# A change to a kernel

A Trainium2 kernel in raw Bass. Each change is traced through the code before it is run; then its result is given, and at the end why.

## The inputs

From the reference program:

~~~python
kernel_name = 'mk_cond_seq_d2_seqx_r4_4821d2'
~~~

The reference program's inputs, by name, type and shape:

~~~text
x: float32 [8, 512, 256]
cond_256: float32 [8, 64]
L0_cond_norm_w: float32 [256, 64]
L0_cond_up_w: float32 [2048, 256]
L0_cond_down_w: float32 [256, 1024]
L1_cond_attn_gamma_w: float32 [256, 64]
L1_cond_attn_beta_w: float32 [256, 64]
L1_cond_W_q: float32 [256, 256]
L1_cond_W_k: float32 [256, 256]
L1_cond_W_v: float32 [256, 256]
L1_cond_W_o: float32 [256, 256]
L1_cond_attn_alpha_w: float32 [256, 64]
L1_cond_ffn_gamma_w: float32 [256, 64]
L1_cond_ffn_beta_w: float32 [256, 64]
L1_cond_gate_w: float32 [1024, 256]
L1_cond_hidden_w: float32 [1024, 256]
L1_cond_out_w: float32 [256, 1024]
L1_cond_out_b: float32 [256]
L1_cond_ffn_alpha_w: float32 [256, 64]
~~~

## The kernel

This version passes the check below. Parts that the changes do not touch are left out, as marked.

~~~python
import concourse.bass as bass
from concourse import mybir
from contextlib import ExitStack
def cond_seq_kernel(nc, x_tok, xT, condT, vec_wT, up_wT, down_wT, wqT, wkT, wvT, woT, gate_wT, hidden_wT,
                    out_wT, out_b, out):
    f32 = mybir.dt.float32
    f32r = mybir.dt.float32r
    bf16 = mybir.dt.bfloat16
    ALU = mybir.AluOpType
    ACT = mybir.ActivationFunctionType
    AX = mybir.AxisListType
    P = 128
# ... lines 13 to 15 left out
    KD = D // P
    S = xT.shape[0] * P // B
    T = S // P
    FF = down_wT.shape[0]
    KF = FF // P
    NH = gate_wT.shape[1] // P
    HD = 16
    G = 4
    J = 4
    GP = G // 2
    W = 512
    EPS = 1e-6
    ROUND = 1.5 * 2.0 ** 23
    QMAX = 127.0
# ... lines 30 to 32 left out
    ctx = ExitStack()
    with ctx:
        def sb(stack, name, shape, dt=f32, side="left"):
            return stack.enter_context(nc.sbuf_tensor(name, shape, dt, side=side))
# ... lines 37 to 51 left out
        gate_w = [sb(ctx, f"gate_w{i}", [P, KD, NH * P], f32r) for i in range(2)]
        hidden_w = [sb(ctx, f"hidden_w{i}", [P, KD, NH * P], f32r) for i in range(2)]
        out_w = [sb(ctx, f"out_w{i}", [P, NH, D], f32r) for i in range(2)]
        wq = [sb(ctx, f"wq{i}", [P, KD, D], f32r) for i in range(2)]
        wk = [sb(ctx, f"wk{i}", [P, KD, D], f32r) for i in range(2)]
        wv = [sb(ctx, f"wv{i}", [P, KD, D], f32r) for i in range(2)]
# ... lines 58 to 63 stand in the diff
        vec_w = sb(staged, "vec_w", [C, 7, D], side="right")
        alpha_sb = sb(staged, "alpha_sb", [B, 3, D], side="right")
        outb_sb = sb(staged, "outb_sb", [B, D], side="right")
        q_st = sb(staged, "q_st", [P, KD, D], side="right")
        k_st = sb(staged, "k_st", [P, KD, D], side="right")
        v_st = sb(staged, "v_st", [P, KD, D], side="right")
        o_st = sb(staged, "o_st", [P, GP, D], side="right")
        staged.close()
        q_stack = sb(ctx, "q_stack", [P, 2 * G, S], f32r, side="right")
        k_stack = sb(ctx, "k_stack", [P, 2 * G, S], f32r, side="right")
        split = sb(ctx, "split", [P, 8, S], f32r, side="right")
# ... lines 75 to 77 left out
        phase1 = ExitStack()
        up_w = [sb(phase1, f"up_w{i}", [P, KD, 2 * FF], f32r) for i in range(2)]
        down_q = sb(phase1, "down_q", [P, KF, D], bf16)
# ... lines 81 to 83 left out
        cond_sb = sb(phase1, "cond_sb", [C, B])
        ones = sb(phase1, "ones", [P, P])
        absum = sb(phase1, "absum", [P, 1])
        mean = sb(phase1, "mean", [P, 1])
        wscale = sb(phase1, "wscale", [P, 1])
# ... lines 89 to 107 left out
        CHUNKS = [slice(FF, FF + W), slice(0, W), slice(FF + W, FF + 2 * W), slice(W, 2 * W)]
# ... lines 109 to 118 left out
        gelu_done = sem("gelu_done")
        h_done = sem("h_done")
        scale_steps = sem("scale_steps")
        dequant_done = sem("dequant_done")
        rounded = sem("rounded")
        quantised = sem("quantised")
# ... lines 125 to 135 left out
        CREDIT1 = {x_split: 1, x_scaled: 2, gelu_done: 2, h_done: 2, quantised: 1, down_done: 2, x1_done: 4, ms_done: 1, rstd_done: 2, ms2_done: 1,
# ... lines 137 to 148 left out
        pair_free = [sem("bank_a_free"), sem("bank_b_free")]
        q_in_high = sem("q_in_high")
# ... lines 151 to 192 left out
        CREDIT2 = {pair_free[0]: 1, pair_free[1]: 1, raw_read: 1, exp_done: 1, pv_done: 2, o_read: 1, on_low: 1,
                   shift_loaded: 1, prod_low: 1, q_in_low: 1, f_in_low: 2,
                   x2_done[0]: 1, x2_done[1]: 1, y_done: 2, y_stored[0]: 1, y_stored[1]: 1}
        def credited(s, value):
            return value + CREDIT1.get(s, CREDIT2.get(s, 0))
        def live(tile, lag):
            return 0 <= tile - lag < B * T
        xt = sb(phase1, "xt", [P, T + 1, D])
        xk = sb(phase1, "xk", [P, 2, KD, P])
        xs = sb(phase1, "xs", [P, KD, P])
        xs_part = [sb(phase1, f"xs_part{i}", [P, 2, KD, P], f32r) for i in range(2)]
        square_junk = sb(phase1, "square_junk", [P, D])
        ss = sb(phase1, "ss", [P, 1])
        ms = sb(phase1, "ms", [P, 1])
        rstd = sb(phase1, "rstd", [P, 2])
        gelu = sb(phase1, "gelu", [P, 2, W])
        h = sb(phase1, "h", [P, FF])
# ... lines 210 to 216 stand in the diff
        square_junk2 = sb(phase1, "square_junk2", [P, D])
        ss2 = sb(phase1, "ss2", [P, 1])
        ms2 = sb(phase1, "ms2", [P, 1])
        rstd2 = sb(phase1, "rstd2", [P, 1])
        xn = sb(phase1, "xn", [P, D])
        xa = sb(phase1, "xa", [P, 2, KD, P])
# ... lines 223 to 228 left out
        def load_tile(sp, n):
# ... lines 230 to 233 left out
            if live(n, TURN):
                m = n - TURN
                sp.wait_ge(quantised, credited(quantised, m + 1))
                sp.wait_ge(down_done, credited(down_done, m - 1))
                sp.dma_start_transpose(qT[:, m % 2, :, :], h_q[:, m % 2, :]).then_inc(q_turned[m % 2], 16)
# ... lines 239 to 291 left out
        def pool_tile(pool, n):
            if live(n, 0):
# ... lines 294 to 296 left out
                nc.gpsimd.tensor_tensor(xs_part[1][:, n % 2, :, :], xs[:], xs_part[0][:, n % 2, :, :].bitcast(f32),
                                        ALU.subtract).then_inc(x_split, 1)
# ... lines 299 to 309 left out
        def pe_tile(pe, n):
# ... lines 311 to 321 left out
            def up_gate(j):
                up(j, 0, gate_bank, FF, gelu_done, up_gate_done)
# ... lines 324 to 351 left out
        def dve_tile(dve, n):
            if live(n, 0):
# ... lines 354 to 356 left out
                nc.vector.tensor_copy(xs_part[0][:, n % 2, :, :], xs[:]).then_inc(x_high, 1)
                dve.wait_ge(square_done, n + 1)
                dve.wait_ge(rstd_done, credited(rstd_done, n))
                nc.vector.tensor_scalar(ms[:], ss[:], 1.0 / D, EPS, ALU.mult, ALU.add).then_inc(ms_done, 1)
            def gate(j):
# ... lines 362 to 367 stand in the diff
            if live(n, UP):
                gate(0)
            if n == 1:
                down_sum_dve(dve)
            if n == 2:
                down_mean_dve(dve)
                down_quantised_dve(dve)
            if live(n, DOWN):
                m = n - DOWN
                nc.vector.tensor_tensor(dequant[:, m % 2:m % 2 + 1], clipped[:, m % 4:m % 4 + 1], wdeq[:], ALU.mult) \
# ... lines 378 to 382 left out
                nc.vector.scalar_tensor_tensor(x1t[:, m % T, :], down_bank[:, 0:D], dequant[:, m % 2:m % 2 + 1],
                                               xt[:, m % (T + 1), :], ALU.mult, ALU.add).then_inc(x1_done, 1)
            if live(n, NORM):
# ... lines 386 to 388 left out
                nc.vector.tensor_scalar(ms2[:], ss2[:], 1.0 / D, EPS, ALU.mult, ALU.add).then_inc(ms2_done, 1)
            if live(n, UP):
# ... lines 391 to 393 left out
                nc.vector.tensor_reduce(amax[:, 0:1], h[:], AX.X, ALU.max, apply_absolute_value=True) \
                    .then_inc(scale_steps, 1)
                dve.wait_ge(scale_steps, 4 * m + 1)
                nc.vector.tensor_scalar(clipped[:, m % 4:m % 4 + 1], amax[:, 0:1], 1e-5, None, ALU.max) \
                    .then_inc(scale_steps, 1)
                dve.wait_ge(scale_steps, 4 * m + 2)
                nc.vector.reciprocal(amax[:, 1:2], clipped[:, m % 4:m % 4 + 1]).then_inc(scale_steps, 1)
# ... lines 401 to 407 stand in the diff
                dve.wait_ge(rstd2_done, credited(rstd2_done, m + 1))
                dve.wait_ge(xn_transposed, credited(xn_transposed, m))
                nc.vector.tensor_scalar(xn[:], x1t[:, m % T, :], rstd2[:], None, ALU.mult).then_inc(xn_done, 1)
            if live(n, UP):
                m = n - UP
# ... lines 413 to 419 stand in the diff
            for i, cols in enumerate(CHUNKS):
                sp.dma_start(up_st[:, :, cols], src[:, :, cols]).then_inc(up_loaded[i], 16)
        def load_down_sp(sp):
            sp.dma_start(down_st[:], down_wT.rearrange("(k p) n -> p k n", p=P)).then_inc(down_loaded, 16)
        def store_alphas_sp(sp):
# ... lines 425 to 454 left out
        def late_low_pool(pool, i):
# ... lines 456 to 458 left out
            nc.gpsimd.tensor_tensor(piece(dst[1], part), piece(src, part), piece(dst[0], part).bitcast(f32), ALU.subtract)
        def load_xa_sp(sp, c):
            sp.dma_start(x_in[:], xa_dram[c].rearrange("t p k n -> p t k n")).then_inc(xa_loaded, 16)
        def xa_of(c):
            return (xa_part, xf_part)[c % 2]
        def xf_of(c):
            return (xa_part, xf_part)[(c + 1) % 2]
        def split_xa_act(act, c):
# ... lines 467 to 476 stand in the diff
        def split_xa_pool(pool, c):
            pool.wait_ge(q_in_high, c + 1)
            nc.gpsimd.tensor_tensor(xa_of(c)[1][:].rearrange("p k (t n) -> p t k n", t=T), x_in[:],
                                    xa_of(c)[0][:].rearrange("p k (t n) -> p t k n", t=T).bitcast(f32),
                                    ALU.subtract).then_inc(q_in_low, 1)
# ... lines 482 to 515 left out
        def scale_dve(dve):
            dve.wait_ge(vectors_done, 1)
            nc.vector.tensor_scalar(par[:, :, 0:KD], vectors_view()[:, :, 0:KD], 1.0, None, ALU.add) \
# ... lines 519 to 523 left out
        def alphas_dve(dve):
# ... lines 525 to 529 left out
            nc.vector.tensor_tensor(alpha_sb[:, 2, :], alpha_sb[:, 1, :], outb_sb[:], ALU.mult) \
                .then_inc(alpha_done, 2)
        def up_low_dve(dve, i):
            cols = CHUNKS[i]
            dve.wait_ge(up_high, i + 1)
            nc.vector.tensor_tensor(up_w[1][:, :, cols], up_st[:, :, cols], up_w[0][:, :, cols].bitcast(f32),
                                    ALU.subtract).then_inc(up_low, 1)
        def down_sum_dve(dve):
            dve.wait_ge(down_loaded, 16)
            nc.vector.tensor_reduce(absum[:], down_st[:], AX.XY, ALU.add, apply_absolute_value=True) \
                .then_inc(down_steps, 1)
        def down_mean_dve(dve):
            dve.wait_ge(mean_summed, 1)
            nc.vector.tensor_scalar(mean[:], psum[5][:, 0:1], 1.0 / (FF * D), 1e-5, ALU.mult, ALU.max) \
                .then_inc(down_steps, 1)
            dve.wait_ge(down_steps, 2)
            nc.vector.tensor_scalar(wdeq[:], mean[:], 1.0 / QMAX, None, ALU.mult).then_inc(wdeq_ready, 1)
            nc.vector.reciprocal(wscale[:], mean[:]).then_inc(down_steps, 1)
            dve.wait_ge(wdeq_ready, 1)
        def down_quantised_dve(dve):
            dve.wait_ge(down_steps, 3)
            nc.vector.tensor_scalar(down_st[:], down_st[:], wscale[:], 1.0, ALU.mult, ALU.min) \
                .then_inc(down_steps, 1)
            dve.wait_ge(down_steps, 4)
            nc.vector.tensor_scalar(down_st[:], down_st[:], -1.0, ROUND, ALU.max, ALU.add) \
                .then_inc(down_steps, 1)
            dve.wait_ge(down_steps, 5)
            nc.vector.tensor_scalar(down_q[:], down_st[:], ROUND, None, ALU.subtract).then_inc(down_steps, 1)
        def phase1_program(eng, tile_step, before):
            for n in range(STEPS):
                before(eng, n)
                tile_step(eng, n)
# ... lines 562 to 573 stand in the diff
                load_up_sp(sp)
            elif n == 2:
                load_down_sp(sp)
                load_late_sp(sp, (0, 1, 2, 3))
            elif n == 3:
# ... lines 579 to 585 left out
            elif n == XA_AT:
# ... lines 587 to 594 left out
            elif 0 <= n - STACK_AT < 4:
                sp.wait_ge(stack_ones, 2)
                for w, half, r in STACK_SP[2 * (n - STACK_AT):2 * (n - STACK_AT) + 2]:
                    sp.wait_ge(pair_free[w], credited(pair_free[w], 1))
                    stack_dma(sp, 0, w, half, r)
        def before_act(act, n):
            if n == 0:
                load_small_act(act)
            elif n == 1:
                for i in range(len(CHUNKS)):
# ... lines 605 to 612 stand in the diff
                    qk_act(act, 0, w, 0, psum[6 + w])
                if n == HALF_AT + w:
                    act.wait_ge(stacked[0], STACK)
                    qk_act(act, 1, w, 1, HALF_BANK[w], True)
            if n in (STACK_AT, STACK_AT + 1):
                act.wait_ge(stack_ones, 2)
                stack_act(act, 0, n - STACK_AT, 0)
        def before_pool(pool, n):
            if n == 0:
                constants_pool(pool)
# ... lines 623 to 630 stand in the diff
        def before_pe(pe, n):
            if n == 0:
                scale_pe(pe)
            elif n == 4:
                vectors_pe(pe)
            for w in range(2):
                if n == QK_AT[w]:
# ... lines 638 to 640 left out
                if n == HALF_AT:
# ... lines 642 to 644 left out
                    qk_pe(pe, 0, 1, w, 1, HALF_BANK[w])
            if n > HALF_AT:
                drain_fill_pe(pe)
            for e in raws_before(n):
                for half in (1, 0):
                    raw_pe(pe, *raw_at(0, e), half)
# ... lines 651 to 654 left out
        def before_dve(dve, n):
# ... lines 656 to 658 left out
                for i in range(len(CHUNKS)):
                    up_low_dve(dve, i)
            elif n == STORE:
                vectors_dve(dve)
                alphas_dve(dve)
# ... lines 664 to 676 stand in the diff
        probs = sb(ctx, "probs", [P, 2 * J, S])
        aalpha = sb(ctx, "aalpha", [P, D])
# ... lines 679 to 685 stand in the diff
        o_pair = sb(ctx, "o_pair", [P, S])
        inv_sum = sb(ctx, "inv_sum", [P, S // 32, 1])
        ss3 = sb(ctx, "ss3", [P, T])
        ms3 = sb(ctx, "ms3", [P, T])
        affine = sb(ctx, "affine", [P, 2 * KD])
# ... lines 691 to 697 left out
        RAWS = 2 * T
        AHEAD = RAWS + 3
        HALVES = 2 * G * T
# ... lines 701 to 708 left out
        def qk_pe(pe, c, m, w, use, bank=None):
            bank = ab[w] if bank is None else bank
            pe.wait_ge(q_in_low, credited(q_in_low, c + 1))
            pe.wait_ge(pair_free[w], credited(pair_free[w], use))
            weight = (wq, wk)[w]
            for i, (a, wp, k) in enumerate(PROJECTION):
                last = nc.tensor.matmul(bank[:], weight[wp][:, k, m * P:(m + 1) * P], xa_of(c)[a][:, k, :],
                                        start=(i == 0), stop=(i == 5))
            last.then_inc(pair_full[w], 1)
        def qk_act(act, m, w, use, bank=None, early=False):
            bank = ab[w] if bank is None else bank
# ... lines 720 to 722 left out
        def qk_dve(dve, m, w, n, bank=None, early=False):
            bank = ab[w] if bank is None else bank
            dve.wait_ge(qk_high, n + w + 1)
            high, low = staging(m, w, early)
            nc.vector.scalar_tensor_tensor(low, bank[:], SOFTMAX_SCALE if w == 0 else 1.0, high.bitcast(f32),
                                           ALU.mult, ALU.subtract).then_inc(pair_free[w], 1)
        def stack_dma(eng, m, w, half, r, early=False):
            part = ((0, 0, 1), (0, 1, 0))[w][r]
            eng.dma_start((q_stack, k_stack)[w][64 * half + r:64 * half + ROWS:ROWS // HD, G * m:G * m + G, :]
                          .bitcast(f32), staging(m, w, early)[part][64 * half:64 * half + 64, :].bitcast(f32)) \
                .then_inc(stacked[m], 16)
        def stack_sp(sp, m, uses, scores=None, all_rows=False, early=False):
            for w in range(2):
                sp.wait_ge(pair_free[w], credited(pair_free[w], uses[w] + 1))
                if scores is not None:
# ... lines 738 to 741 left out
        def stack_act(act, m, half, use, scores=None):
            act.wait_ge(pair_free[1], credited(pair_free[1], use + 1))
            if scores is not None:
# ... lines 745 to 747 left out
        def v_pe(pe, c, m, use):
            pe.wait_ge(q_in_low, credited(q_in_low, c + 1))
            pe.wait_ge(pair_free[m], credited(pair_free[m], use))
            for t in range(HALF):
                tok = (m * HALF + t) * P
                for i, (a, wp, k) in enumerate(PROJECTION):
                    last = nc.tensor.matmul(ab[m][:, t * D:(t + 1) * D], xa_of(c)[a][:, k, tok:tok + P],
                                            wv[wp][:, k, :], start=(i == 0), stop=(i == 5))
            last.then_inc(pair_full[m], 1)
        def v_act(act, c, m, use):
            act.wait_ge(pv_done, credited(pv_done, c * 16))
            act.wait_ge(pair_full[m], use + 1)
# ... lines 760 to 765 stand in the diff
            slot, qt = 2 * g + e // T, e % T
            if half == 1:
                if e == 0 and g % 2 == 0:
                    pe.wait_ge(stacked[g // 2], (b + 1) * STACK)
                pe.wait_ge(raw_read, credited(raw_read, b * (RAWS * G) + (RAWS * g + e)))
# ... lines 771 to 775 left out
        def raw_half_pe(pe, b, g, e, half, n):
            slot, qt = 2 * g + e // T, e % T
            before = b * (RAWS * G) + RAWS * g + e
            if half == 1 and e == 0 and g % 2 == 0:
                pe.wait_ge(stacked[g // 2], (b + 1) * STACK)
            if half == 1 and n > 0:
                pe.wait_ge(raw_one_read, n)
            else:
                pe.wait_ge(raw_read, credited(raw_read, before))
            rows = slice(64 * half, 64 * half + ROWS)
            nc.tensor.matmul(raw_pair[:, half, :], q_stack[rows, slot, qt * P:(qt + 1) * P],
                             k_stack[rows, slot, :], start=True, stop=True) \
                .then_inc(raw_one_full if half == 1 else raw_full, 1)
        def maximum_halves_dve(dve, b, g, e, n):
            dve.wait_ge(raw_one_full, n + 1)
            nc.vector.reduce_max(rowmax[:, e + RAWS:e + RAWS + 1], raw_pair[:, 1, :], AX.X).then_inc(raw_one_read, 1)
            dve.wait_ge(raw_full, b * (RAWS * G) + (RAWS * g + e + 1))
            nc.vector.reduce_max(rowmax[:, e:e + 1], raw_pair[:, 0, :], AX.X).then_inc(raw_read, 1)
        def maximum_dve(dve, b, g, e):
            dve.wait_ge(raw_full, b * (RAWS * G) + (RAWS * g + e + 1))
            nc.vector.reduce_max(rowmax[:, e:e + RAWS + 1:RAWS], raw_pair[:], AX.X).then_inc(raw_read, 1)
        def shift_dve(dve, b, g):
            n = J * T
            dve.wait_ge(raw_read, credited(raw_read, b * (RAWS * G) + RAWS * (g + 1)))
            nc.vector.tensor_scalar(shift[:, 0:n], rowmax[:], -1.0, None, ALU.mult).then_inc(shift_high, 1)
            dve.wait_ge(shift_high, b * G + (g + 1))
            nc.vector.scalar_tensor_tensor(shift[:, n:2 * n], rowmax[:], -1.0, shift[:, 0:n].bitcast(f32), ALU.mult,
                                           ALU.subtract).then_inc(shift_low, 1)
            dve.wait_ge(shift_low, b * G + (g + 1))
            dve.wait_ge(shift_loaded, credited(shift_loaded, (b * G + g) * SHIFTS))
# ... lines 806 to 812 left out
        def shift_sp(sp, b, g, blocks=P // 32):
            sp.wait_ge(shift_turned, b * G + (g + 1))
            for part in range(2):
                for i in range(blocks):
                    shift_dma(sp, g, part, i)
        def shift_act(act, b, g):
            act.wait_ge(shift_turned, b * G + (g + 1))
            for part in range(2):
                for i in range(P // 64, P // 32):
                    shift_dma(act, g, part, i)
        def score_pe(pe, b, g, kt, j):
# ... lines 824 to 826 left out
            if kt == 0 and j == 0:
                pe.wait_ge(shift_loaded, credited(shift_loaded, (b * G + (g + 1)) * SHIFTS))
# ... lines 829 to 837 left out
        def values_pe(pe, b, g, kt, v_use=None):
            if v_use is not None:
                m = kt // HALF
                pe.wait_ge(pair_free[m], credited(pair_free[m], v_use[m] + 1))
            pe.wait_ge(exp_done, credited(exp_done, b * 64 + (16 * g + J * (kt + 1))))
            if kt == 0:
                pe.wait_ge(o_read, credited(o_read, b * G + g))
# ... lines 845 to 852 left out
        def sums_dve(dve, b, g):
            if g > 0:
                dve.wait_ge(norm_steps, b * (2 * G) + 2 * g)
            dve.wait_ge(pv_done, credited(pv_done, b * 16 + 4 * (g + 1)))
            nc.vector.transpose(o_tok[:], o_bank[:]).then_inc(o_read, 1)
        def divide_dve(dve, b, g):
            blocks = o_tok[:].rearrange("p (q d) -> p q d", d=32)
            dve.wait_ge(o_read, credited(o_read, b * G + (g + 1)))
            nc.vector.reciprocal(inv_sum[:], blocks[:, :, HD:HD + 1]).then_inc(norm_steps, 1)
            dve.wait_ge(norm_steps, b * (2 * G) + (2 * g + 1))
            pairs = o_pair[:].rearrange("p (q e d) -> p q e d", e=2, d=HD)
            nc.vector.tensor_tensor(pairs[:, :, g % 2, :], blocks[:, :, 0:HD],
                                    inv_sum[:].broadcast_to([P, S // 32, HD]), ALU.mult).then_inc(norm_steps, 1)
        def turn_dve(dve, b, gp):
            dve.wait_ge(norm_steps, b * (2 * G) + (4 * gp + 4))
            dve.wait_ge(on_low, credited(on_low, b * GP + gp))
            nc.vector.transpose(o_sb[:], o_pair[:]).then_inc(on_done, 1)
        def normalise_act(act, b, gp, wo_use=None):
            act.wait_ge(on_done, b * GP + (gp + 1))
            if wo_use is not None:
                act.wait_ge(pair_free[1], credited(pair_free[1], wo_use + 1))
            nc.scalar.activation(split[:, gp, :], o_sb[:], ACT.Copy).then_inc(on_high, 1)
        def normalise_pool(pool, b, gp):
            pool.wait_ge(on_high, b * GP + (gp + 1))
            nc.gpsimd.tensor_tensor(split[:, 4 + gp, :], o_sb[:], split[:, gp, :].bitcast(f32), ALU.subtract) \
# ... lines 878 to 884 left out
        def wo_pe(pe, c, t, use):
# ... lines 886 to 888 left out
            if t % HALF == 0:
                pe.wait_ge(pair_free[m], credited(pair_free[m], use))
# ... lines 891 to 897 left out
        def wo_dve(dve, c, m, use):
# ... lines 899 to 901 left out
            nc.vector.tensor_tensor(by_tiles(scratch[m]), bank_view(m),
                                    aalpha[:].unsqueeze(1).broadcast_to([P, HALF, D]), ALU.mult) \
                .then_inc(pair_free[m], 1)
        def x2_dve(dve, c, m, use, rows=None):
            dve.wait_ge(x1_loaded, (c + 1) * 16)
            if rows is None:
                dve.wait_ge(y_stored[m], credited(y_stored[m], c * 16))
            dve.wait_ge(pair_free[m], credited(pair_free[m], use + 1))
            nc.vector.tensor_tensor(halves(rows or x2, m), halves(x1_in, m), by_tiles(scratch[m]), ALU.add) \
# ... lines 911 to 918 left out
        def mean_dve(dve, c):
            dve.wait_ge(square3_done, 2 * c + 2)
            nc.vector.tensor_scalar(ms3[:], ss3[:], 1.0 / D, EPS, ALU.mult, ALU.add).then_inc(ms3_done, 1)
# ... lines 922 to 924 left out
        def scaled_wo_pool(pool, step):
            halves_of = [x_in[:, 2 * n:2 * n + 2, :, :].rearrange("p t k n -> p t (k n)") for n in range(2)]
            scale = aalpha[:].unsqueeze(1).broadcast_to([P, GP, D])
            if step < 2:
                pool.wait_ge(aalpha_loaded, B * 16)
                nc.gpsimd.tensor_tensor(halves_of[step], wo[step][:].bitcast(f32), scale, ALU.mult) \
                    .then_inc(alpha_product, 1)
            elif step == 2:
                pool.wait_ge(alpha_product, 2)
                nc.gpsimd.tensor_tensor(halves_of[0], halves_of[0], halves_of[1], ALU.add).then_inc(alpha_product, 1)
            else:
                pool.wait_ge(scaled_high, 1)
                nc.gpsimd.tensor_tensor(wo[1][:], halves_of[0], wo[0][:].bitcast(f32), ALU.subtract) \
                    .then_inc(scaled_low, 1)
        def scaled_wo_act(act):
            act.wait_ge(alpha_product, 3)
            nc.scalar.activation(wo[0][:], x_in[:, 0:2, :, :].rearrange("p t k n -> p t (k n)"), ACT.Copy) \
# ... lines 942 to 944 left out
        def last_normed_rows(t):
            return x_in[:, t, :, :].rearrange("p k n -> p (k n)")
        def normed_dve(dve, c, rows=None, normed=None):
            dve.wait_ge(rstd3_done, c + 1)
            for t in range(HALF):
                last = nc.vector.tensor_scalar((normed or normed_rows)(t), (rows or x2)[:, t, :], rstd3[:, t:t + 1], None, ALU.mult)
# ... lines 951 to 957 left out
        def bias_pool(pool, c, rows=None):
# ... lines 959 to 961 left out
            nc.gpsimd.tensor_tensor(rows[:], rows[:], fbias[:].unsqueeze(1).broadcast_to([P, T, D]), ALU.add) \
                .then_inc(x2_biased, 1)
        def xf_pe(pe, c, use, normed=None):
            pe.wait_ge(xn3_done, 2 * c + 2)
            for k in (0, 1) if normed else (1, 0):
                pe.wait_ge(pair_free[k], credited(pair_free[k], use[k]))
# ... lines 968 to 973 left out
        def xf_dve(dve, c, use):
            dve.wait_ge(pair_free[1], credited(pair_free[1], use[1] + 1))
            nc.vector.tensor_copy(xf_of(c)[0][:, 1, :].rearrange("p (t n) -> p t n", t=T), x_in[:, :, 1, :]) \
                .then_inc(f_in_copied, 1)
        def affine_rows_act(act, c, k):
            nc.scalar.activation(x_in[:, :, k, :], ab[k][:].rearrange("p (t n) -> p t n", t=T), ACT.Identity,
                                 bias=affine[:, KD + k:KD + k + 1], scale=affine[:, k:k + 1]).then_inc(pair_free[k], 1)
# ... lines 981 to 999 left out
        def xf_pool(pool, c, use, order):
            for k in order:
                pool.wait_ge(pair_free[k], credited(pair_free[k], use[k] + 1))
                if k == 1:
                    pool.wait_ge(f_in_copied, c + 1)
                nc.gpsimd.tensor_tensor(xf_of(c)[1][:, k, :].rearrange("p (t n) -> p t n", t=T), x_in[:, :, k, :],
                                        xf_of(c)[0][:, k, :].rearrange("p (t n) -> p t n", t=T).bitcast(f32),
                                        ALU.subtract).then_inc(f_in_low, 1)
        def work_bank(n, f, spare):
            return psum[n] if spare and f % 2 == 1 else ab[n]
        def hidden_pe(pe, c, n, f, use, spare=False):
# ... lines 1011 to 1013 left out
            pe.wait_ge(pair_free[n], credited(pair_free[n], use + (max(f - 1, 0) if spare else f)))
# ... lines 1015 to 1021 left out
        def gate_act(act, c, f, use, spare=False):
            act.wait_ge(pair_full[0], use + (f + 1))
            if f > 0:
                act.wait_ge(pair_free[1], credited(pair_free[1], use + f))
            nc.scalar.activation(scratch[0][:], work_bank(0, f, spare)[:], ACT.Tanh, scale=0.5).then_inc(tanh_done, 1)
        def gate_dve(dve, c, f, spare=False):
            dve.wait_ge(tanh_done, c * NH + (f + 1))
            nc.vector.scalar_tensor_tensor(scratch[0][:], scratch[0][:], 1.0, work_bank(0, f, spare)[:], ALU.add, ALU.mult) \
                .then_inc(pair_free[0], 1)
        def product_dve(dve, c, f, use, spare=False):
            dve.wait_ge(pair_free[0], credited(pair_free[0], use + (f + 1)))
            dve.wait_ge(prod_low, credited(prod_low, c * NH + f))
            dve.wait_ge(pair_full[1], use + (f + 1))
            nc.vector.scalar_tensor_tensor(scratch[1][:], scratch[0][:], 0.5, work_bank(1, f, spare)[:], ALU.mult, ALU.mult) \
                .then_inc(pair_free[1], 1)
        def product_act(act, c, f, use, staged):
            if f == RESERVED:
                act.wait_ge(stacked[1], staged * STACK)
            act.wait_ge(pair_free[1], credited(pair_free[1], use + (f + 1)))
            nc.scalar.activation(hid[0][:, f, :], scratch[1][:], ACT.Copy).then_inc(prod_high, 1)
        def product_pool(pool, c, f):
            pool.wait_ge(prod_high, c * NH + (f + 1))
            nc.gpsimd.tensor_tensor(hid[1][:, f, :], scratch[1][:], hid[0][:, f, :].bitcast(f32), ALU.subtract) \
                .then_inc(prod_low, 1)
        def out_pe(pe, c, t, half, use):
            m = t // HALF
            if half == 0 and t % HALF == 0:
                pe.wait_ge(pair_free[m], credited(pair_free[m], use))
# ... lines 1050 to 1058 left out
        def out_dve(dve, c, m, use):
            dve.wait_ge(fscale_loaded, (c + 1) * 16)
            dve.wait_ge(prod_low, credited(prod_low, c * NH + NH))
            dve.wait_ge(pair_full[m], use + 1)
            nc.vector.tensor_tensor(by_tiles(scratch[m]), bank_view(m),
                                    fscale[:].unsqueeze(1).broadcast_to([P, HALF, D]), ALU.mult).then_inc(pair_free[m], 1)
        def out_pool(pool, c, m, use):
            pool.wait_ge(x2_biased, c + 1)
# ... lines 1067 to 1073 stand in the diff
        def plan(ffn, following):
            table = [[] for _ in range(HALVES)]
            if ffn:
                table[0] = [("qk", 1, 0), ("qk", 1, 1)]
                for m in range(2):
                    table[V_AT[m]] = [("v", m)]
# ... lines 1080 to 1082 left out
            if following:
                for w in range(2):
                    table[(QK0_AT if ffn else QK0_FIRST)[w]] = [("qk", 0, w)]
            if ffn:
# ... lines 1087 to 1092 left out
                for n, pieces in enumerate(OUT_PIECES if following else OUT_PIECES[:LAST_PIECES]):
                    table[OUT_AT + n] = [("out", t, half) for t, half in pieces]
            return table
        def uses(ffn, following):
            qk0 = ["qk0"] * (following > 0)
# ... lines 1098 to 1102 left out
            n = len(orders[0])
            at["hidden"] = n
            at["out"] = n + NH
            return at, (n + NH + 1 if ffn else n)
        def both(u, stage):
# ... lines 1108 to 1114 stand in the diff
            for i in range(FILL):
                nc.tensor.matmul(ab[1][:], wo[0][:, i % GP, 0:P], wo[1][:, 0:2, :].rearrange("p g n -> p (g n)"),
                                 start=(i == 0), stop=(i == FILL - 1))
        def fill_last_pe(pe, h, u, at):
            if h == LAST_FILLS[0]:
                pe.wait_ge(pair_free[0], credited(pair_free[0], u + at["wo"][0] + 1))
            for i in range(LAST_FILL):
# ... lines 1122 to 1129 stand in the diff
                nc.tensor.matmul(ab[0][:], wo[0][:, i % GP, 0:P], wo[1][:, 0:2, :].rearrange("p g n -> p (g n)"),
                                 start=(i == 0), stop=(i == count - 1))
        BEFORE = 2
        USES_FIRST, USES_LOOP = uses(False, 2)[1], uses(True, 2)[1]
        def last_of(b, g):
# ... lines 1135 to 1148 stand in the diff
                excursion_pe(pe, b, h, ffn, following)
                if not ffn and h == 1:
                    pe.wait_ge(xa_done, credited(xa_done, B * T))
                n = h // 2
                if h % 2 == 0 and (n > 0 or ffn):
# ... lines 1154 to 1157 left out
                if not following and h == XF_AT + 1:
                    fill_behind_pe(pe, u, at)
                if not following and h in LAST_FILLS:
# ... lines 1161 to 1174 left out
        def act_batch(act, b, u, ffn, following):
            table, at = plan(ffn, following), uses(ffn, following)[0]
            for h in range(HALVES):
# ... lines 1178 to 1186 left out
                if ffn and h == V_AT[1] + 1:
# ... lines 1188 to 1190 left out
                for p in done:
                    if p[0] == "hidden":
                        product_act(act, b - 1, p[1], u + at["hidden"], b + 1)
                        if not following and p[1] == 3:
                            scaled_wo_act(act)
                if ffn and h == 0:
                    qk_act(act, 1, 0, u + at["qk1"][0])
                if ffn and h == 1:
# ... lines 1199 to 1206 stand in the diff
                    normalise_act(act, b, 0, u + at["wo"][1] if ffn else None)
                for m in range(2):
                    if ffn and h == WO_AT + 1 + m:
                        squares_act(act, b - 1, m)
                if ffn and h == WO_AT + 3:
# ... lines 1212 to 1219 stand in the diff
            table, at = plan(ffn, following), uses(ffn, following)[0]
            for h in range(HALVES + 1):
                g = h // 2 // T
                done = table[h - 1] if h > 0 else []
                for p in done:
                    if p in (("qk", 1, 1), ("qk", 0, 1)):
                        qk_dve(dve, p[1], 1, 4 * b + (2 if p[1] == 1 else 4))
# ... lines 1227 to 1231 left out
                        product_dve(dve, b - 1, p[1], u + at["hidden"])
                    elif p[0] == "out" and p[1] % HALF == HALF - 1 and p[2] == 1:
                        out_dve(dve, b - 1, p[1] // HALF, u + at["out"])
                if ffn and h == WO_AT + 3:
                    affine_dve(dve, b - 1)
# ... lines 1237 to 1248 stand in the diff
                    x2_dve(dve, b - 1, 0, u + at["wo"][0])
                if ffn and h == WO_AT + 3:
                    normed_dve(dve, b - 1)
                for p in done:
                    if p[0] == "gate":
                        gate_dve(dve, b - 1, p[1])
                    elif p == ("qk", 0, 0):
                        qk_dve(dve, 0, 0, 4 * b + 4)
                if h < HALVES and h % 8 == 0 and (g > 0 or ffn):
# ... lines 1258 to 1260 left out
                if ffn and h == 0:
                    qk_dve(dve, 1, 0, 4 * b + 2)
# ... lines 1263 to 1268 left out
        def pool_batch(pool, b, u, ffn, following):
            table, at = plan(ffn, following), uses(ffn, following)[0]
            for h in range(HALVES + 1):
                g = h // 2 // T
                done = table[h - 1] if h > 0 else []
                if ffn and h == 1:
# ... lines 1275 to 1282 stand in the diff
                    rstd_pool(pool, b - 1)
                if ffn and h == XF_AT:
                    xf_pool(pool, b - 1, both(u, at["xf"]), (1, 0))
                    bias_pool(pool, b - 1)
                for p in done:
                    if p[0] == "hidden":
                        product_pool(pool, b - 1, p[1])
                        if not following and p[1] < 4:
# ... lines 1291 to 1302 left out
            for m in range(2):
                sp.wait_ge(y_done, credited(y_done, 2 * c + (m + 1)))
                sp.dma_start(out[c, m * HALF * P:(m + 1) * HALF * P, :].rearrange("(t p) n -> p t n", p=P),
                             halves(x2, m)).then_inc(y_stored[m], 16)
        def sp_batch(sp, b, u, ffn, following):
# ... lines 1308 to 1315 stand in the diff
            if following > 1:
                sp.wait_ge(q_in_low, credited(q_in_low, b + 2))
                load_xa_sp(sp, b + 2)
# ... lines 1319 to 1332 stand in the diff
        LAST_OUT = BEFORE + USES_FIRST + (B - 2) * USES_LOOP + uses(True, 0)[0]["out"]
        LAST_BANKS = (psum[2], psum[5], psum[6], psum[7])
        def sp_before(sp):
            phase1_program(sp, load_tile, before_sp)
            sp.wait_ge(alpha_stored, 16)
            shift_sp(sp, 0, 0)
# ... lines 1339 to 1373 left out
        def pe_before(pe):
# ... lines 1375 to 1377 left out
            pe.wait_ge(pair_free[1], credited(pair_free[1], 2))
# ... lines 1379 to 1387 left out
        def last_x2_dve(dve, t):
# ... lines 1389 to 1391 left out
            last = nc.vector.tensor_tensor(x1_in[:, t, :], x1_in[:, t, :], LAST_WO_BANKS[t][:, 0:D], ALU.add)
# ... lines 1393 to 1408 left out
        def first_hidden_pe(pe, c, use):
            pe.wait_ge(f_in_high, c + 1)
            pe.wait_ge(f_in_copied, c + 1)
            for n in range(2):
                pe.wait_ge(pair_free[n], credited(pair_free[n], use))
# ... lines 1414 to 1423 left out
        def pe_after(pe):
            pe.wait_ge(raw_read, credited(raw_read, B * RAWS * G))
            pe.wait_ge(pair_free[0], credited(pair_free[0], END))
# ... lines 1427 to 1429 left out
            values_pe(pe, B - 1, G - 1, T - 1)
# ... lines 1431 to 1456 left out
        def last_out_dve(dve, t):
# ... lines 1458 to 1460 left out
            nc.vector.tensor_tensor(scaled, LAST_BANKS[t][:, 0:D], fscale[:], ALU.mult).then_inc(out_scaled, 1)
            dve.wait_ge(x2_biased, B)
            dve.wait_ge(out_scaled, t + 1)
            nc.vector.tensor_tensor(x1_in[:, t, :], x1_in[:, t, :], scaled, ALU.add).then_inc(out_added, 1)
        def last_split_dve(dve):
            dve.wait_ge(on_high, B * GP)
            nc.vector.tensor_tensor(split[:, 4 + GP - 1, :], o_sb[:], split[:, GP - 1, :].bitcast(f32), ALU.subtract) \
                .then_inc(on_low, 1)
        def last_xf_dve(dve):
            c = B - 1
            dve.wait_ge(f_in_high, c + 1)
            nc.vector.tensor_scalar(x_in[:, :, 0, :], ab[0][:].rearrange("p (t n) -> p t n", t=T),
                                    affine[:, 0:1], affine[:, KD:KD + 1], ALU.mult, ALU.add).then_inc(pair_free[0], 1)
            dve.wait_ge(pair_free[0], credited(pair_free[0], END + 1))
            nc.vector.tensor_tensor(xf_of(c)[1][:, 0, :].rearrange("p (t n) -> p t n", t=T), x_in[:, :, 0, :],
                                    xf_of(c)[0][:, 0, :].rearrange("p (t n) -> p t n", t=T).bitcast(f32),
                                    ALU.subtract).then_inc(f_in_low, 1)
        def dve_after(dve):
            normalise_dve(dve, B - 1, G - 1)
# ... lines 1480 to 1545 left out
~~~

## The check

Each version is built for the chip and then run in the instruction-level simulator with its race detector on. The run must end, and the outputs must be finite and agree with the reference within bounds. A version can fail by a data race, a semaphore race, a deadlock, NaN or inf, wrong values, a read of memory that it has not written, or a refusal by the build. The simulator fills memory that was never written with NaN and refuses most reads of bytes that still belong to an earlier tile.

## Change 1, to the kernel above

~~~diff
--- before.py
+++ after.py
@@ -58,6 +58,7 @@
         wo = [sb(ctx, f"wo{i}", [P, GP, D], f32r) for i in range(2)]
         x_in = sb(ctx, "x_in", [P, T, KD, P])
         xa_part = [sb(ctx, f"xa_part{i}", [P, KD, S], f32r) for i in range(2)]
+        xf_part = [sb(ctx, f"xf_part{i}", [P, KD, S], f32r) for i in range(2)]
         staged = ExitStack()
         up_st = sb(staged, "up_st", [P, KD, 2 * FF], side="right")
         down_st = sb(staged, "down_st", [P, KF, D], side="right")
@@ -210,7 +211,6 @@
         amax = sb(phase1, "amax", [P, 3])
         clipped = sb(phase1, "clipped", [P, 4])
         dequant = sb(phase1, "dequant", [P, 2])
-        h_rounded = sb(phase1, "h_rounded", [P, FF])
         h_q = sb(phase1, "h_q", [P, 2, FF], bf16)
         qT = sb(phase1, "qT", [P, 2, KF, P], bf16)
         x1t = sb(phase1, "x1t", [P, T, D])
@@ -362,6 +362,8 @@
                 m = n - UP
                 dve.wait_ge(up_val_done, 2 * m + j + 1)
                 dve.wait_ge(gelu_done, credited(gelu_done, 2 * m + j + 1))
+                if j == 0 and m >= 1:
+                    dve.wait_ge(quantised, credited(quantised, m))
                 nc.vector.scalar_tensor_tensor(h[:, j * W:(j + 1) * W], val_bank[j][:],
                                                rstd[:, m % 2:m % 2 + 1], gelu[:, j, :], ALU.mult, ALU.mult) \
                     .then_inc(h_done, 1)
@@ -401,7 +403,7 @@
                 dve.wait_ge(scale_steps, 4 * m + 3)
                 nc.vector.tensor_scalar(amax[:, 2:3], amax[:, 1:2], QMAX, None, ALU.mult).then_inc(scale_steps, 1)
                 dve.wait_ge(scale_steps, 4 * m + 4)
-                nc.vector.tensor_scalar(h_rounded[:], h[:], amax[:, 2:3], ROUND, ALU.mult, ALU.add) \
+                nc.vector.tensor_scalar(h[:], h[:], amax[:, 2:3], ROUND, ALU.mult, ALU.add) \
                     .then_inc(rounded, 1)
             if live(n, NORM):
                 m = n - NORM
@@ -413,7 +415,7 @@
                 dve.wait_ge(rounded, m + 1)
                 if m >= 2:
                     dve.wait_ge(q_turned[m % 2], m // 2 * 16)
-                nc.vector.tensor_scalar(h_q[:, m % 2, :], h_rounded[:], ROUND, QMAX, ALU.subtract, ALU.min) \
+                nc.vector.tensor_scalar(h_q[:, m % 2, :], h[:], ROUND, QMAX, ALU.subtract, ALU.min) \
                     .then_inc(quantised, 1)
         def load_up_sp(sp):
             src = up_wT.rearrange("(k p) n -> p k n", p=P)
@@ -467,10 +469,10 @@
             act.wait_ge(xa_loaded, (c + 1) * 16)
             nc.scalar.activation(xa_of(c)[0][:].rearrange("p k (t n) -> p t k n", t=T), x_in[:], ACT.Copy) \
                 .then_inc(q_in_high, 1)
-        def split_first_pool(pool, k):
-            pool.wait_ge(q_in_high, 1)
-            last = nc.gpsimd.tensor_tensor(xa_part[1][:, k, :].rearrange("p (t n) -> p t n", t=T), x_in[:, :, k, :],
-                                           xa_part[0][:, k, :].rearrange("p (t n) -> p t n", t=T).bitcast(f32),
+        def split_first_pool(pool, c, k):
+            pool.wait_ge(q_in_high, c + 1)
+            last = nc.gpsimd.tensor_tensor(xa_of(c)[1][:, k, :].rearrange("p (t n) -> p t n", t=T), x_in[:, :, k, :],
+                                           xa_of(c)[0][:, k, :].rearrange("p (t n) -> p t n", t=T).bitcast(f32),
                                            ALU.subtract)
             if k == KD - 1:
                 last.then_inc(q_in_low, 1)
@@ -562,12 +564,12 @@
         PIECES = [(n, part) for n in range(7) for part in range((1, 1, 1, 1, 4, 4, 4)[n])]
         def pieces_at(n):
             return [i for i in range(len(PIECES)) if n == (3 + i if i < 2 else 5 + (i - 2) // 2)]
-        XA_AT, SPLIT_AT, ONES_AT, QK_AT, STACK_AT = 11, 13, (15, 16), (16, 17), 19
+        XA_AT, SPLIT_AT, ONES_AT, QK_AT, STACK_AT = 11, (13, 21), (15, 16), (16, 17), 19
         RAWS_AT, XA_NEXT_AT = 23, 17
         HALF_AT, HALF_BANK = B * T + DOWN - 1, (psum[3], psum[2])
         DRAIN_FILL = 6
         def raws_before(n):
-            return (n - RAWS_AT,) if 0 <= n - RAWS_AT < AHEAD else ()
+            return (n - RAWS_AT,) if 0 <= n - RAWS_AT < AHEAD_FIRST else ()
         STACK_SP = [(0, half, r) for half in range(2) for r in range(ROWS // HD)] + [(1, half, 0) for half in range(2)]
         def before_sp(sp, n):
             if n == 1:
@@ -605,8 +607,9 @@
                     up_high_act(act, i)
             for i in pieces_at(n):
                 late_high_act(act, i)
-            if n == SPLIT_AT:
-                split_xa_act(act, 0)
+            for c in range(2):
+                if n == SPLIT_AT[c]:
+                    split_xa_act(act, c)
             for w in range(2):
                 if n == QK_AT[w] + 1:
                     act.wait_ge(alpha_stored, 16)
@@ -623,8 +626,9 @@
             for i in pieces_at(n - 1):
                 late_low_pool(pool, i)
             for k in range(KD):
-                if n == SPLIT_AT + 1 + k:
-                    split_first_pool(pool, k)
+                for c in range(2):
+                    if n == SPLIT_AT[c] + 1 + k:
+                        split_first_pool(pool, c, k)
             for half in range(2):
                 if n == ONES_AT[half]:
                     nc.gpsimd.memset(k_stack[:, G * half:G * (half + 1), :].bitcast(f32), 1.0).then_inc(stack_ones, 1)
@@ -664,13 +668,15 @@
             for w in range(2):
                 if n == QK_AT[w] + 1:
                     qk_dve(dve, 0, w, 0, psum[6 + w])
-                if n == HALF_AT + w:
-                    qk_dve(dve, 1, w, 2, HALF_BANK[w], True)
+            if n == HALF_AT:
+                qk_dve(dve, 1, 0, 2, HALF_BANK[0], True)
             for e in raws_before(n):
                 b, g, r = raw_at(0, e)
                 maximum_dve(dve, b, g, r)
                 if r == RAWS - 1:
                     shift_dve(dve, b, g)
+            if n == HALF_AT + 1:
+                qk_dve(dve, 1, 1, 2, HALF_BANK[1], True)
         phase1.close()
         hid = [sb(ctx, f"hid{i}", [P, NH, S], f32r) for i in range(2)]
         v_ext = sb(ctx, "v_ext", [P, T, G * J, HD + 1])
@@ -679,7 +685,6 @@
         fscale = sb(ctx, "fscale", [P, D])
         fbias = sb(ctx, "fbias", [P, D])
         x1_in = sb(ctx, "x1_in", [P, T, D])
-        xf_part = [sb(ctx, f"xf_part{i}", [P, KD, S], f32r) for i in range(2)]
         x2 = sb(ctx, "x2", [P, T, D])
         o_sb = sb(ctx, "o_sb", [P, S])
         o_tok = sb(ctx, "o_tok", [P, S])
@@ -760,6 +765,11 @@
             nc.scalar.activation(v_ext[:, m * HALF:(m + 1) * HALF, :, 0:HD],
                                  ab[m][:].rearrange("p (t h d) -> p t h d", t=HALF, d=HD), ACT.Copy) \
                 .then_inc(pair_free[m], 1)
+        AHEAD_FIRST = AHEAD + 2
+        def raw_of(b, h, ffn):
+            if ffn or h + AHEAD >= RAWS * G:
+                return raw_at(b, h + AHEAD)
+            return raw_at(b, h + AHEAD_FIRST) if h + AHEAD_FIRST < RAWS * G else None
         def raw_at(b, n):
             return b + n // (RAWS * G), n % (RAWS * G) // RAWS, n % RAWS
         def raw_pe(pe, b, g, e, half):
@@ -1067,7 +1077,7 @@
             pool.wait_ge(pair_free[m], credited(pair_free[m], use + 1))
             nc.gpsimd.tensor_tensor(halves(x2, m), halves(x2, m), by_tiles(scratch[m]), ALU.add).then_inc(y_done, 1)
         WO_AT = 2
-        QK0_FIRST, QK0_AT, V_AT, TO_STACK = (4, 5), (5, 7), (1, 4), 16
+        QK0_FIRST, QK0_AT, V_AT, TO_STACK = (3, 5), (5, 7), (1, 4), 16
         OUT_PIECES = ([(0, 0)], [(2, 0)], [(0, 1)], [(1, 0)], [(1, 1)], [(2, 1)], [(3, 0)], [(3, 1)])
         LAST_PIECES = 5
         XF_AT, FFN_AT, OUT_AT, SPLIT_NEXT = 6, 8, 24, 25
@@ -1108,7 +1118,7 @@
             return tuple(u + n for n in stage)
         FILL = 3
         LONG_FILLS = {6: 2, 20: 7}
-        FILL_FIRST, FILL_NEXT = 3, QK0_FIRST[1] + 1
+        FILL_NEXT = QK0_FIRST[1] + 1
         LAST_FILLS, LAST_FILL = (5,), 2
         def fill_behind_pe(pe, u, at):
             pe.wait_ge(pair_free[1], credited(pair_free[1], u + at["xf"][1] + 1))
@@ -1122,8 +1132,6 @@
                 nc.tensor.matmul(ab[0][:], wo[0][:, i % GP, 0:P], wo[1][:, 0:2, :].rearrange("p g n -> p (g n)"),
                                  start=(i == 0), stop=(i == LAST_FILL - 1))
         def fill_pe(pe, h, u, at, count):
-            if h == FILL_FIRST:
-                pe.wait_ge(pair_free[0], credited(pair_free[0], u + at["v"][0] + 1))
             if h == FILL_NEXT:
                 pe.wait_ge(pair_free[0], credited(pair_free[0], u + at["qk0"][0] + 1))
             for i in range(count):
@@ -1135,14 +1143,16 @@
             return (b, g - 1) if g > 0 else (b - 1, G - 1)
         def excursion_pe(pe, b, h, ffn, following):
             g, kt = h // 2 // T, h // 2 % T
-            rb, rg, e = raw_at(b, h + AHEAD)
-            raws = following or h + AHEAD < RAWS * G
+            raws = raw_of(b, h, ffn) is not None and (following or h + AHEAD < RAWS * G)
+            if raws:
+                rb, rg, e = raw_of(b, h, ffn)
+            n = h if h + AHEAD_FIRST < RAWS * G else h - (AHEAD_FIRST - AHEAD)
             for x in range(2):
                 score_pe(pe, b, g, kt, 2 * (h % 2) + x)
                 if raws and ffn:
                     raw_pe(pe, rb, rg, e, 1 - x)
                 elif raws:
-                    raw_half_pe(pe, rb, rg, e, 1 - x, h)
+                    raw_half_pe(pe, rb, rg, e, 1 - x, n)
         def pe_batch(pe, b, u, ffn, following):
             table, at = plan(ffn, following), uses(ffn, following)[0]
             for h in range(HALVES):
@@ -1199,8 +1209,6 @@
                     normalise_act(act, b - 1, GP - 1)
                 if h == 1 or (h == 2 and not ffn):
                     v_act(act, b, h - 1, u + at["v"][h - 1])
-                if not ffn and h == 2:
-                    split_xa_act(act, b + 1)
                 if following > 1 and h == SPLIT_NEXT:
                     split_xa_act(act, b + 2)
                 if g == 2 and h % 8 == 2:
@@ -1212,8 +1220,8 @@
                     normed_act(act, b - 1)
                 if ffn and h == XF_AT:
                     xf_act(act, b - 1, both(u, at["xf"]), b + 2 if following else b + 1)
-                if not ffn and h % RAWS == RAWS - 3:
-                    shift_act(act, *raw_at(b, h - 1 + AHEAD)[:2])
+                if not ffn and h == HALVES - 3:
+                    shift_act(act, b + 1, 0)
                 if following and h in (TO_STACK, TO_STACK + 1):
                     stack_act(act, 0, h - TO_STACK, u + at["qk0"][1], b * 64 + 32)
         def dve_batch(dve, b, u, ffn, following):
@@ -1237,12 +1245,13 @@
                     mean_dve(dve, b - 1)
                 if ffn and h == XF_AT + 1:
                     xf_dve(dve, b - 1, both(u, at["xf"]))
-                if h < HALVES and (following or h + AHEAD < RAWS * G):
-                    rb, rg, e = raw_at(b, h + AHEAD)
+                if h < HALVES and raw_of(b, h, ffn) is not None and (following or h + AHEAD < RAWS * G):
+                    rb, rg, e = raw_of(b, h, ffn)
                     if ffn:
                         maximum_dve(dve, rb, rg, e)
                     else:
-                        maximum_halves_dve(dve, rb, rg, e, h)
+                        n = h if h + AHEAD_FIRST < RAWS * G else h - (AHEAD_FIRST - AHEAD)
+                        maximum_halves_dve(dve, rb, rg, e, n)
                     if e == RAWS - 1:
                         shift_dve(dve, rb, rg)
                 if ffn and h == WO_AT + 1:
@@ -1275,8 +1284,6 @@
                     normalise_pool(pool, b - 1, GP - 1)
                 if g == 2 and h % 8 == 2:
                     normalise_pool(pool, b, 0)
-                if not ffn and h == 2:
-                    split_xa_pool(pool, b + 1)
                 if following > 1 and h == SPLIT_NEXT:
                     split_xa_pool(pool, b + 2)
                 if ffn and h == WO_AT + 3:
@@ -1308,8 +1315,7 @@
             at = uses(ffn, following)[0]
             if ffn:
                 stack_sp(sp, 1, both(u, at["qk1"]), all_rows=True)
-            blocks = P // 32 if ffn else P // 64
-            shift_sp(sp, b, 1, blocks)
+            shift_sp(sp, b, 1)
             if ffn:
                 sp.wait_ge(f_in_low, credited(f_in_low, b * KD))
             sp_x1(sp, b)
@@ -1319,14 +1325,14 @@
             if ffn:
                 sp.wait_ge(x2_biased, b)
             sp_fbias(sp, b)
-            shift_sp(sp, b, 2, blocks)
+            shift_sp(sp, b, 2)
             if following:
                 stack_sp(sp, 0, both(u, at["qk0"]), b * 64 + 32)
             if ffn:
                 sp_fscale(sp, b - 1)
-            shift_sp(sp, b, 3, blocks)
+            shift_sp(sp, b, 3)
             if following:
-                shift_sp(sp, b + 1, 0, blocks)
+                shift_sp(sp, b + 1, 0, P // 32 if ffn else P // 64)
             if ffn:
                 sp_store(sp, b - 1)
         END = BEFORE + USES_FIRST + (B - 2) * USES_LOOP + uses(True, 0)[1]
~~~

### Trace

**1. Hunks in order.**
- `xf_part` (2 × [P,KD,S] f32r) now stands on `ctx` beside `xa_part`. `h_rounded` goes.
- `gate(j)` gains a wait on `quantised`. The rounding is done in place in `h`, and `h_q` reads `h`.
- `split_first_pool` takes `c` and uses `xa_of(c)`. Tables: `SPLIT_AT` = (13, 21), and `raws_before` has `AHEAD_FIRST` trips.
- `before_act` and `before_pool` run the split for c = 0 and 1.
- `before_dve`: the second early `qk_dve` moves behind the raw maxima.
- The late `xf_part` goes. `AHEAD_FIRST` and `raw_of` are new.
- `QK0_FIRST` (4,5) becomes (3,5). `FILL_FIRST` and its wait go.
- `excursion_pe` and `dve_batch` use `raw_of` and a counter `n`.
- ACT and Pool lose the h = 2 splits. `shift_act` runs only at h = 29. SP sends every block of shifts 1 to 3.

**2. Sizes.** `x` is [8, 512, 256], so S = 512, D = 256, T = 4, KD = 2, and `x_in[:, 2n:2n+2]` viewed as [P,2,KD·P] matches `wo` [P,GP,D]. RAWS = 8, AHEAD = 11, AHEAD_FIRST = 13, HALVES = 32, RAWS·G = 32.

**3. Space.** `xf_part` adds 8192 bytes to phase 1 and `h_rounded` returns 4096, so phase 1 grows by 4096. The plan (two slots per f in 8..23, weight pieces of 4) gives NH = 8.
- Printed `ctx`: 3·16384 + 12288 + 4096 + 4096 + 8192 + 8192 = 86016.
- Printed phase 1: 32768 + 4096 + 512 + 5120 + 2048 + 1024 + 4096 + 1024 + 4096 (gelu) + 4096 (h) + 4096 (h_q) + 4096 (qT) + 4096 (x1t) + 1024 + 1024 + 2048 = 75264, plus about 100 of small columns.
- Right side: 49152. Total about 210530.

The Trainium skill's SBUF page gives 224 − 16, about 208 KiB usable. About 2.2 KiB remain for the tiles of lines 37–51 and 75–77, which are left out. The printed sum fits and the whole cannot be formed. Phase 2 holds the same bytes as before.

**4. In-place `h`.** Could the next tile overwrite `h` before it is quantised? Tile m's chain is reduce, clip, reciprocal, times QMAX, `wait_ge(scale_steps, 4 * m + 4)`, rounding into `h`, `wait_ge(rounded, m + 1)`, quantise. Next is `gate(0)` of tile m+1, one step later. SP waits `credited(quantised, m + 1)` for tile m, so `credited(quantised, m)` in `gate` means tiles 0..m−1. For m = 1 that is tile 0, issued one step earlier on the same engine, so there is no cycle. For m = 0 no wait is due. The rest of `gate` follows j = 0 on the DVE queue. The output pattern equals the input pattern, so the partial overlap that the skill's VectorE page warns of does not arise. `h` is f32, as `h_rounded` was.

**5. Split of c = 1.** At step 21 ACT waits `xa_loaded` 32 and writes `xf_part[0]`. At steps 22 and 23 Pool waits `q_in_high` 2 and writes `xf_part[1]` for k = 0 and 1, and only k = KD−1 increments `q_in_low`. The bytes are `ctx` bytes that no phase-1 tile shares. The c = 1 load at XA_NEXT_AT = 17 is in left-out lines, but before this change its data already waited in `x_in` until h = 2. SP's reload of `x_in` waits `credited(q_in_low, b + 2)`, so both splits are over. One increment per batch leaves the later counts unchanged. All operands are SBUF, as Pool needs.

**6. Raw indices.** The prelude covers n = 23..35, raws 0..12, all with g ≤ 1, so only `stacked[0]` is needed. In batch 0, h = 0 gives raw 13, h = 18 gives raw 31, h = 19 and 20 give `None`, h = 21 gives raw 32 = (1,0,0) and h = 31 gives raw 42. Batch 1 starts with 43 at h + 11. The series has no gap. `n` runs 0..18, then 21 − 2 = 19. At h = 21 PE waits `raw_one_read` 19, reached after h = 18. DVE waits `raw_one_full` 20, which that matmul supplies. At h = 0, n = 0 waits `raw_read` for 13 maxima, so the pair of banks is free. If `raw_of` is `None`, `raws` is False and `rb` is not used.

Does the phase have 36 steps? STEPS is left out. ACT and DVE work at HALF_AT + 1 = B·T + DOWN needs STEPS above that. The old trips reached n = 33, which B = 8 fits. With DOWN = 3, step 35 exists. This stays an inference.

**7. Shifts.** Maxima of raws 15, 23, 31 and 39 fall at h = 2, 10, 18 and 28. `shift_dve` for g waits for the loads of g − 1. SP sends all 4 blocks × 2 parts for g = 1, 2, 3. For (1,0) SP sends blocks 0..1 and ACT sends 2..3 at h = 29, so each group still totals SHIFTS. SP's `stack_sp` waits for 32 scores, finished by h = 15, and shift 2 precedes it, so score h = 16 is fed. Shift 3 follows for h = 24. No cycle appears.

**8. DVE order at HALF_AT + 1.** DVE takes the maximum before `qk_dve(1, 1)`. PE must reach that raw without needing `pair_free[1]` from it. PE issues both half products at HALF_AT, earlier. `drain_fill_pe` lies between and its body is left out, so nothing printed makes a cycle.

**9. Earlier qk and the fills.** `qk` w = 0 at h = 3 writes `ab[0]` after waiting `pair_free[0]` for the v use, which ACT frees at h = 1. Its c = 1 operand was split in phase 1. ACT and DVE read it at h = 4. A fill into `ab[0]` at h = 4 would have no wait, since only h = 6 (FILL_NEXT) waits for qk0. The call of `fill_pe` is in lines 1154–1157, left out, and a use of `FILL_FIRST` there would break too. The printed `LONG_FILLS` names only 6 and 20, both at or after FILL_NEXT. No failure follows from printed lines.

**10. Addresses under phase 2.** `hid`, `v_ext`, `probs` and `x1_in` keep their offsets over phase 1. `x2` and `o_*` slide down 8192 while `x1t` and later tiles slide 4096, so `o_tok` and `o_pair` now meet about where `x1t` was. `o_tok` is first written after `pv_done`, near h = 8, behind PE's `xa_done` wait for all tiles and DVE's own phase 1. Whether the last x1 stores are ordered before it lies in left-out SP lines.

**11. Weighing.** No certain fault stands. Possible ones are space (about 2.2 KiB for unseen tiles), an unseen fill at h = 4, and the `x1t` overlap. The riskiest new access is the in-place `h` against the next gate, closed by `dve.wait_ge(quantised, credited(quantised, m))`. The raw and shift counts all agree. The forecast is a pass.

Verdict before the run: it passes the check (chance of passing: 66 in 100).

### Result

The version passed the check. It also gave the right result on a Trainium2 chip.

## Why change 1 passed

A near version failed with a data race:

~~~text
RaceCondition: Single-core race (core 0)
WRITE(h) without proper synchronization with prior op READ(h) which is DVE instruction #18, but this WRITE is only synchronized with DVE instructions through #17.
Prior Instruction I-11252 : DVE TensorScalarPtr wait:S[rounded]>=1 out=[dt.bfloat16@h_q_set:[[2048, 128], [1, 1024]]] in=[dt.float32@h_set:[[1024, 128], [1, 1024]], 12582912, 127] op0=AluOpType.subtract reverse0=False op1=AluOpType.min reverse1=False apply_transpose=False is_tensor_scalar_addr=False is_scalar_tensor_tensor=False is_tensor_tensor_scan=False negate_second_output=False  update:S[quantised]++1
[cut]
~~~

From that version to this one:

~~~diff
--- before.py
+++ after.py
@@ -363,4 +363,6 @@
                 dve.wait_ge(up_val_done, 2 * m + j + 1)
                 dve.wait_ge(gelu_done, credited(gelu_done, 2 * m + j + 1))
+                if j == 0 and m >= 1:
+                    dve.wait_ge(quantised, credited(quantised, m))
                 nc.vector.scalar_tensor_tensor(h[:, j * W:(j + 1) * W], val_bank[j][:],
                                                rstd[:, m % 2:m % 2 + 1], gelu[:, j, :], ALU.mult, ALU.mult) \
@@ -667,6 +669,6 @@
                 if n == QK_AT[w] + 1:
                     qk_dve(dve, 0, w, 0, psum[6 + w])
-                if n == HALF_AT + w:
-                    qk_dve(dve, 1, w, 2, HALF_BANK[w], True)
+            if n == HALF_AT:
+                qk_dve(dve, 1, 0, 2, HALF_BANK[0], True)
             for e in raws_before(n):
                 b, g, r = raw_at(0, e)
@@ -674,4 +676,6 @@
                 if r == RAWS - 1:
                     shift_dve(dve, b, g)
+            if n == HALF_AT + 1:
+                qk_dve(dve, 1, 1, 2, HALF_BANK[1], True)
         phase1.close()
         hid = [sb(ctx, f"hid{i}", [P, NH, S], f32r) for i in range(2)]
~~~

The place most easily broken is `h`. Once `h_rounded` is gone, `h` is written by `gate`, rounded in place and read by the `h_q` line; the next tile's `gate(0)` then overwrites it on the same engine.

The line that keeps this right is `dve.wait_ge(quantised, credited(quantised, m))`, under `if j == 0 and m >= 1:`. The `h_q` instruction of tile m−1 increments `quantised`, so the wait orders that read before the write. For m = 1 it covers tile 0; for m = 0 no reader precedes.

The near version lacks these two lines. Its message names I-11252: it waits `S[rounded]>=1`, reads `h`, subtracts 12582912, takes the minimum with 127 and updates `quantised`. That is the `h_q` line, with m = 0 since the wait is `m + 1`. The `WRITE(h)` is ordered only through DVE instruction #17, and the read is #18. The writer's own line is cut; it is likely tile 1's `gate(0)`.

The deciding rule comes from the message: program order on DVE does not satisfy the race detector for a write after a read. The Trainium skill's VectorE page measures stale reads after writes without a semaphore, but does not give this reverse case. What the near version does on a chip: not run.

The trace in hindsight. Step 4 decided it: it asked whether the next tile could overwrite `h` and closed the question with the line that the near version lacks. The raw series (13 to 31, then 32 to 42, then 43), the counter 0 to 18 then 19, the shifts at h = 2, 10, 18 and 28, and the printed byte sum of about 210530 recount the same.

Step 3 could not form the whole space sum, step 6 guessed B and DOWN, and steps 8, 9 and 10 rested on left-out lines. The result settles that the build found room, that no fill or late store broke the check, and that the run ended.

To carry over. When a separate result buffer is dropped and a stage works in place, check that the next tile's first write of that buffer is ordered after its last reader by a wait that covers that reader or an explicit drain, even when both run on VectorE.
